# A change to a kernel

A Trainium2 kernel in raw Bass. Each change is traced through the code before it is run; then its result is given, and at the end why.

## The inputs

From the reference program:

~~~python
kernel_name = 'mk_perceiver_d2_seqx_r4_2e2080'
~~~

The reference program's inputs, by name, type and shape:

~~~text
x: float32 [1, 256, 512]
ctx_2048: float32 [1, 4096, 512]
L0_xattn_Wq: float32 [512, 512]
L0_xattn_Wk: float32 [512, 512]
L0_xattn_Wv: float32 [512, 512]
L0_attn_Wq: float32 [512, 512]
L0_attn_bq: float32 [512]
L0_attn_Bq: float32 [16, 512]
L0_attn_Aq: float32 [512, 16]
L0_attn_Wk: float32 [512, 512]
L0_attn_bk: float32 [512]
L0_attn_Bk: float32 [16, 512]
L0_attn_Ak: float32 [512, 16]
L0_attn_Wv: float32 [512, 512]
L0_attn_bv: float32 [512]
L0_attn_Bv: float32 [16, 512]
L0_attn_Av: float32 [512, 16]
L0_attn_Wo: float32 [512, 512]
L0_attn_bo: float32 [512]
L0_attn_Bo: float32 [16, 512]
L0_attn_Ao: float32 [512, 16]
L0_ffn_gate_w: float32 [16, 512]
L0_ffn_w_gate: float32 [16, 512, 352]
L0_ffn_w_up: float32 [16, 512, 352]
L0_ffn_w_down: float32 [16, 352, 512]
L0_ffn_ws_gate: float32 [512, 704]
L0_ffn_ws_up: float32 [512, 704]
L0_ffn_ws_down: float32 [704, 512]
L1_xattn_wq: float32 [512, 512]
L1_xattn_bq: float32 [512]
L1_xattn_wkv: float32 [1024, 512]
L1_xattn_bkv: float32 [1024]
L1_xattn_wp: float32 [512, 512]
L1_xattn_bp: float32 [512]
L1_attn_wq: float32 [512, 512]
L1_attn_wk: float32 [512, 128]
L1_attn_wv: float32 [512, 128]
L1_attn_wo: float32 [512, 512]
L1_ffn_wg: float32 [32, 512]
L1_ffn_w1: float32 [32, 512, 192]
L1_ffn_v1: float32 [32, 512, 192]
L1_ffn_w2: float32 [32, 192, 512]
~~~

## The kernel

This version passes the check below. Parts that the changes do not touch are left out, as marked.

~~~python
from contextlib import ExitStack
import concourse.bass as bass
import numpy as np
from concourse import mybir
F32 = mybir.dt.float32
F32R = mybir.dt.float32r
F16 = mybir.dt.float16
BF16 = mybir.dt.bfloat16
ALU = mybir.AluOpType
ACT = mybir.ActivationFunctionType
AX = mybir.AxisListType.X
P = 128
D = 512
# ... lines 14 to 22 left out
def stage_setup(nc, ctx, A):
# ... lines 24 to 30 left out
    g.neg_half = ctx.enter_context(nc.sbuf_tensor("neg_half", [P, 64], F32))
    g.bank = [ctx.enter_context(nc.psum_tensor(f"bank{i}", [P, 512], F32)) for i in range(8)]
    g.norms = 0
    g.step, g.var_ready, g.rstd_ready, g.normed, g.turned = (
        ctx.enter_context(nc.semaphore("norm_" + n)) for n in ("step", "var_ready", "rstd_ready", "normed", "turned"))
# ... lines 36 to 38 left out
    with nc.semaphore("first_of_stages") as first:
        g.stage_semaphores = range(first.num, 256)
    with nc.Block() as block:
# ... lines 42 to 46 left out
        def _(pool):
            pool.memset(g.ident[:, :], 0.0).then_inc(cleared, 1)
            pool.memset(g.ones[:, :], 1.0)
            pool.memset(g.neg_half[:, :], -0.5)
# ... lines 51 to 56 left out
def stage_layernorm(nc, g, tag):
    with ExitStack() as ctx:
# ... lines 59 to 64 left out
        with nc.Block() as block:
# ... lines 66 to 70 left out
            def _(dve):
# ... lines 72 to 79 left out
                for t in range(NT):
                    dve.tensor_scalar(g.xn[:, t, :], g.x[:, t, :], mv[:, t, 0:1], rstd[:, t:t + 1],
                                      ALU.subtract, ALU.mult).then_inc(g.normed, 1)
# ... lines 83 to 85 left out
            def _(pool):
                pool.wait_ge(g.var_ready, i + 1)
                pool.tensor_tensor(rstd[:, :], veps[:, :], g.neg_half[:, 0:NT], ALU.pow).then_inc(g.rstd_ready, 1)
# ... lines 89 to 98 left out
            def _(act):
                act.wait_ge(g.turned, 2 * i + 2)
                act.activation(g.xnT[:, 2:4, :].rearrange("p c n -> p (c n)"), g.bank[1][:, :], ACT.Copy)
# ... lines 102 to 108 left out
XH = 32
XHD = D // XH
XP = XH // 2
XG = XH // 4
RMS_EPS = 1e-6
def stage_cross0_queries(nc, g, A, q_pad):
    with ExitStack() as ctx:
        def sb(name, shape, dt):
            return ctx.enter_context(nc.sbuf_tensor("q0_" + name, shape, dt))
        def sem(name):
            return ctx.enter_context(nc.semaphore("q0_" + name))
        w = sb("w", [P, NC, D], F32)
        sq = sb("sq", [P, NT, D], F32)
        ss = sb("ss", [P, NT * XH], F32)
        ms = sb("ms", [P, NT * XH], F32)
        rs = sb("rs", [P, NT * XH], F32)
        qn = sb("qn", [P, NT, D], F32)
        stack = sb("stack", [P, NT, XH, 4, XHD], F16)
        w_loaded, projected, squared, summed, powered, step, stacked, turned, qstep, pad_cleared = (
            sem(n) for n in ("w_loaded", "projected", "squared", "summed", "powered", "step", "stacked",
                             "turned", "qstep", "pad_cleared"))
        with nc.Block() as block:
# ... lines 131 to 134 left out
            def _(pool):
# ... lines 136 to 138 left out
                pool.tensor_scalar(ms[:, :], ss[:, :], 1.0 / XHD, RMS_EPS, ALU.mult, ALU.add).then_inc(step, 1)
                pool.wait_ge(step, 1)
                pool.tensor_tensor(rs[:, :], ms[:, :], g.neg_half[:, 0:NT * XH], ALU.pow).then_inc(powered, 1)
            @block.tensor
            def _(pe):
# ... lines 144 to 150 left out
                for p in range(XP):
# ... lines 152 to 159 left out
            def _(act):
# ... lines 161 to 164 left out
                for b in range(4):
                    act.wait_ge(turned, b + 1)
                    v = g.bank[2 + b][:, :].bitcast(F16).rearrange("p (a n) -> p a n", a=4)
                    act.activation(q_pad[0:64, 4 * b:4 * b + 4, 0:L], v[0:64], ACT.Copy)
            @block.vector
            def _(dve):
                for t in range(NT):
                    dve.wait_ge(squared, t + 1)
                    last = dve.tensor_reduce(ss[:, t * XH:(t + 1) * XH],
                                             sq[:, t, :].rearrange("p (h d) -> p h d", d=XHD), AX, ALU.add)
# ... lines 175 to 177 left out
                for t in range(NT):
                    r = rs[:, t * XH:(t + 1) * XH].unsqueeze(2).to_broadcast([P, XH, XHD])
                    dve.tensor_tensor(qn[:, t, :].rearrange("p (h d) -> p h d", d=XHD),
                                      g.bank[t][:, :].rearrange("p (h d) -> p h d", d=XHD), r,
                                      ALU.mult).then_inc(qstep, 1)
                    n += 1
                    dve.wait_ge(qstep, n)
                    q3 = qn[:, t, :].rearrange("p (h d) -> p h d", d=XHD)
                    dve.tensor_scalar(q3, q3, XHD ** -0.5, None, ALU.mult).then_inc(qstep, 1)
# ... lines 187 to 191 left out
                    dve.tensor_tensor(stack[:, t, :, 1, :], q3, stack[:, t, :, 0, :],
                                      ALU.subtract).then_inc(qstep, 1)
# ... lines 194 to 201 left out
def split_weights(nc, g, tag, src, raw, hi, lo, n):
    with ExitStack() as ctx:
# ... lines 204 to 206 left out
        with nc.Block() as block:
# ... lines 208 to 214 left out
            def _(act):
                for i in range(n):
                    act.wait_ge(loaded[i % 2], 16 * (i // 2 + 1))
                    act.activation(hi[:, i, :], raw[:, i % 2, :], ACT.Copy).then_inc(rounded, 1)
            @block.vector
            def _(dve):
                for i in range(n):
                    dve.wait_ge(rounded, i + 1)
                    dve.tensor_tensor(lo[:, i, :], raw[:, i % 2, :], hi[:, i, :].bitcast(F32),
                                      ALU.subtract).then_inc(split, 1)
# ... lines 225 to 228 left out
def stage_cross0(nc, g, A):
    with ExitStack() as ctx:
        def sb(name, shape, dt):
            return ctx.enter_context(nc.sbuf_tensor("x0_" + name, shape, dt))
        def sem(name):
            return ctx.enter_context(nc.semaphore("x0_" + name))
        q_pad = sb("q_pad", [P, XP, 2 * L], F16)
        stage_cross0_queries(nc, g, A, q_pad)
        w_hi = sb("w_hi", [P, NC, 2 * D], F32R)
        w_lo = sb("w_lo", [P, NC, 2 * D], F32R)
        w_raw = sb("w_raw", [P, 2, 2 * D], F32)
        split_weights(nc, g, "x0w_", A["x0_wkvT"], w_raw, w_hi, w_lo, NC)
        ctx_raw = sb("ctx_raw", [P, 2, NC * P], F32)
        ctx_hi = sb("ctx_hi", [P, 2, NC * P], F32R)
        ctx_lo = sb("ctx_lo", [P, 2, NC * P], F32R)
        sq = sb("sq", [P, D], F32)
        ss = sb("ss", [P, XH], F32)
        ms = sb("ms", [P, XH], F32)
        rs = sb("rs", [P, XH], F32)
        kn = sb("kn", [P, D], F32)
        k_stack = sb("k_stack", [P, XH, 4, XHD], F16)
        keysT = sb("keysT", [P, 2, XP, P], F16)
        vals = sb("vals", [P, 2, XH, XHD + 1], F32)
        probs = sb("probs", [P, 4, 2 * L], F32)
        zeros = sb("zeros", [P, 512], BF16)
        oT = sb("oT", [P, XG, L], F32)
# ... lines 255 to 272 stand in the diff
                body(2 * i + 1, 1, True, True)
            body(MT - 2, 0, True, False)
            body(MT - 1, 1, False, False)
        with nc.Block() as block:
            @block.sync
            def _(sp):
                for n in range(2):
                    sp.dma_start(ctx_raw[:, n, :], A["ctxT"][n]).then_inc(ctx_loaded[n], 16)
                with sp.Fori(0, MT // 2 - 1) as i:
                    for u in range(2):
                        sp.wait_ge(ctx_split, 2 * i + u + 1)
                        sp.dma_start(ctx_raw[:, u, :], A["ctxT"][2 * i + u + 2]).then_inc(ctx_loaded[u], 16)
            @block.gpsimd
            def _(pool):
                pool.memset(vals[:, :, :, XHD:XHD + 1], 1.0)
# ... lines 288 to 294 stand in the diff
            def _(pe):
                def project(n, s, c, half):
                    if c == 0 and half == 0:
                        pe.wait_ge(ctx_split, n + 1)
                    a = [b[:, s, c * P:(c + 1) * P] for b in (ctx_hi, ctx_lo)]
                    w = [b[:, c, half * D:(half + 1) * D] for b in (w_hi, w_lo)]
                    last = product3(pe, (k_bank, v_bank)[half][:, :], a, w, c == 0, c == NC - 1)
# ... lines 302 to 310 stand in the diff
                        p = half * (XP // 2) + i
                        last = pe.transpose(bank[:, i * P:(i + 1) * P],
                                            k_stack[:, 2 * p:2 * p + 2, :, :].rearrange("p h s d -> p (h s d)"),
                                            g.ident16[:, :])
                    last.then_inc((turned_a, turned_b)[half], 1)
                def values(T, u, j):
                    pe.wait_ge(probs_ready, 16 * T + j + 1 + SCORE_BANKS)
                    for a in range(2):
                        h = 2 * j + a
                        q, grp = h % 4, h // 4
                        last = pe.matmul(acc[grp // 2][32 * q:32 * q + XHD + 1, (grp % 2) * L:(grp % 2 + 1) * L],
                                         vals[:, u, h, :], probs[:, j % PROB_SLOTS, a * L:(a + 1) * L],
                                         start=False, stop=False, skip_group_check=True)
                    last.then_inc(pv_done, 1)
                pe.wait_ge(consts_ready, 1)
                for b in acc:
                    last = pe.matmul(b[:, :], zeros[:, 0:P], zeros[:, :], start=True, stop=False,
                                     skip_group_check=True)
                for half in range(2):
# ... lines 330 to 342 stand in the diff
                                  stop=True).then_inc(scores_ready, 1)
                        if prep and j in K_AT:
                            project(T + 1, 1 - u, K_AT.index(j), 0)
                        if prep and j in V_AT:
                            project(T + 1, 1 - u, V_AT.index(j), 1)
                        if j >= 2:
                            values(T, u, j - 2)
                    if prep:
# ... lines 351 to 358 stand in the diff
                def square(n):
                    act.wait_ge(k_projected, n + 1)
                    act.activation(sq[:, :], k_bank[:, :], ACT.Square).then_inc(k_squared, 1)
                def take_values(n, s):
                    act.wait_ge(v_projected, n + 1)
                    act.activation(vals[:, s, :, 0:XHD], v_bank[:, :].rearrange("p (h d) -> p h d", d=XHD),
                                   ACT.Copy).then_inc(vals_ready, 1)
                def take_keys(n, s):
                    act.wait_ge(turned_b, n + 1)
                    act.activation(keysT[:, s, XP // 2:XP, :].rearrange("p a n -> p (a n)"),
                                   v_bank[:, :].bitcast(F16), ACT.Copy).then_inc(keys_b_ready, 1)
# ... lines 370 to 376 stand in the diff
                        act.wait_ge(pv_done, 16 * T + j + 1)
                        act.activation(probs[:, j % PROB_SLOTS, :], s_bank[j % 2][:, :],
                                       ACT.Exp).then_inc(probs_ready, 1)
# ... lines 380 to 388 stand in the diff
                def split_ctx(n, s):
                    dve.wait_ge(ctx_loaded[s], 16 * (n // 2 + 1) if isinstance(n, int) else n * 8 + 16 - 8 * s)
                    dve.tensor_copy(ctx_hi[:, s, :], ctx_raw[:, s, :]).then_inc(ctx_hi_ready, 1)
                    dve.wait_ge(ctx_hi_ready, n + 1)
                    dve.tensor_tensor(ctx_lo[:, s, :], ctx_raw[:, s, :], ctx_hi[:, s, :].bitcast(F32),
                                      ALU.subtract).then_inc(ctx_split, 1)
                def stack(n):
                    dve.wait_ge(k_squared, n + 1)
                    dve.tensor_reduce(ss[:, :], sq[:, :].rearrange("p (h d) -> p h d", d=XHD), AX,
                                      ALU.add).then_inc(k_summed, 1)
                    dve.wait_ge(k_summed, n + 1)
# ... lines 400 to 418 stand in the diff
                                    k_bank[:, :].bitcast(F16)).then_inc(keys_a_ready, 1)
                dve.sem_inc(pv_done, PROB_SLOTS)
                for n in range(2):
                    split_ctx(n, n)
                stack(0)
                take_keys(0, 0)
                def body(T, u, prep, split):
                    if split:
                        dve.wait_ge(v_projected, T + 1)
                        split_ctx(T + 2, u)
                    if prep:
                        dve.wait_ge(turned_b, T + 1)
                        stack(T + 1)
                        take_keys(T + 1, 1 - u)
                turns(dve, body)
        with nc.Block() as block:
            @block.scalar
            def _(act):
                for b in range(4):
                    act.activation(oT[:, 2 * b:2 * b + 2, :].rearrange("p a n -> p (a n)"), g.bank[b][:, :],
                                   ACT.Copy).then_inc(oT_ready, 1)
# ... lines 440 to 449 left out
            def _(dve):
                for t in range(NT):
                    dve.wait_ge(oT_turned, t + 1)
                    for i in range(2):
                        v = g.bank[4 + 2 * t + i][:, :].rearrange("p (h d) -> p h d", d=32)
                        dve.reciprocal(rsum[:, t, 16 * i:16 * i + 16], v[:, :, XHD]).then_inc(rsum_ready, 1)
                for t in range(NT):
                    for i in range(2):
                        v = g.bank[4 + 2 * t + i][:, :].rearrange("p (h d) -> p h d", d=32)
                        dve.wait_ge(rsum_ready, 2 * NT)
                        dve.tensor_tensor(o[:, t, i * L:(i + 1) * L].rearrange("p (h d) -> p h d", d=XHD),
                                          v[:, :, 0:XHD],
                                          rsum[:, t, 16 * i:16 * i + 16].unsqueeze(2).to_broadcast([P, 16, XHD]),
                                          ALU.mult).then_inc(o_ready, 1)
                dve.wait_ge(o_ready, 2 * NT)
                dve.tensor_tensor(g.x[:, :, :], g.x[:, :, :], o[:, :, :], ALU.add)
def attention_core(nc, g, tag, pairs, scale, q_of, k_of, pv_of, mask, outT):
    LAG, S_BANKS, SLOTS = 3, 4, 4
    items = pairs * NT
    with ExitStack() as ctx:
        def sb(name, shape, dt):
            return ctx.enter_context(nc.sbuf_tensor(tag + name, shape, dt))
        def sem(name):
            return ctx.enter_context(nc.semaphore(tag + name))
# ... lines 474 to 480 left out
        (scores_ready, masked_ready, peak_ready, shift_ready, exps_ready, inverse_ready, probs_ready, turned,
         probsT_ready, pv_done) = (sem(n) for n in ("scores_ready", "masked_ready", "peak_ready", "shift_ready",
                                                    "exps_ready", "inverse_ready", "probs_ready", "turned",
                                                    "probsT_ready", "pv_done"))
        with nc.Block() as block:
            @block.tensor
            def _(pe):
                def turn(i):
                    pe.wait_ge(probs_ready, i + 1)
                    if i >= 2:
                        pe.wait_ge(probsT_ready, i - 1)
                    for kt in range(NT):
                        for a in range(2):
                            n = kt * 2 + a
                            last = pe.transpose(g.bank[4 + i % 2][:, n * P:(n + 1) * P],
                                                probs[:, i % SLOTS, a, kt * P:(kt + 1) * P], g.ident[:, :])
                    last.then_inc(turned, 1)
# ... lines 498 to 503 left out
                for i in range(items + LAG + 1):
# ... lines 505 to 509 left out
                    if LAG <= i < items + LAG:
                        turn(i - LAG)
# ... lines 512 to 515 left out
            def _(dve):
                def find_shift(i):
                    dve.wait_ge(scores_ready, i + 1)
                    s = g.bank[i % S_BANKS][:, :].rearrange("p (a k) -> p a k", a=2)
                    if mask is not None:
                        if i >= SLOTS:
                            dve.wait_ge(exps_ready, 2 * (i - SLOTS) + 2)
                        dve.tensor_tensor(masked[:, i % SLOTS, :, :], s,
                                          mask[:, i % 2, :].unsqueeze(1).to_broadcast([P, 2, L]),
# ... lines 525 to 529 left out
                    dve.tensor_scalar(shift[:, i, :], peak[:, i, :], -scale, None, ALU.mult).then_inc(shift_ready, 1)
                def divide(i):
# ... lines 532 to 534 left out
                    for a in range(2):
                        last = dve.tensor_scalar(probs[:, i % SLOTS, a, :], probs[:, i % SLOTS, a, :],
                                                 inverse[:, i, a:a + 1], None, ALU.mult)
# ... lines 538 to 546 left out
            def _(act):
# ... lines 548 to 556 left out
                def take(i):
# ... lines 558 to 561 left out
                    act.activation(probsT[:, p % 2, :, :, t * P:(t + 1) * P],
                                   g.bank[4 + t][:, :].rearrange("p (k a n) -> p k a n", k=NT, a=2),
                                   ACT.Copy).then_inc(probsT_ready, 1)
# ... lines 565 to 570 left out
                act.activation(outT[:, 2:4, :].rearrange("p c n -> p (c n)"), g.bank[7][:, :], ACT.Copy)
A_H, A_HD, RANK, LORA = 16, 32, 16, 0.5
def stage_attn0(nc, g, A):
    with ExitStack() as ctx:
        def sb(name, shape, dt):
            return ctx.enter_context(nc.sbuf_tensor("a0_" + name, shape, dt))
        def sem(name):
            return ctx.enter_context(nc.semaphore("a0_" + name))
# ... lines 579 to 587 left out
        w_loaded = [sem("w_loaded_" + n) for n in names]
        down_loaded, up_loaded, low_made, low_cleared, pad_cleared, q_done, k_done, v_done, lowo_made = (
            sem(n) for n in ("down_loaded", "up_loaded", "low_made", "low_cleared", "pad_cleared", "q_done",
                             "k_done", "v_done", "lowo_made"))
        with nc.Block() as block:
# ... lines 593 to 629 left out
            def _(dve):
                dve.wait_ge(low_cleared, 1)
                dve.wait_ge(low_made, 1)
                for n in range(3):
                    dve.tensor_scalar(low[0:RANK, n, :], g.bank[n][0:RANK, 0:L], LORA, None,
                                      ALU.mult).then_inc(lowo_made, 1)
# ... lines 636 to 643 left out
            def _(act):
                act.wait_ge(q_done, 1)
                for b in range(2):
                    act.activation(qT[:, 2 * b:2 * b + 2, :].rearrange("p c n -> p (c n)"), g.bank[4 + b][:, :],
                                   ACT.Copy)
                act.wait_ge(v_done, 1)
                for t in range(NT):
                    act.activation(v[:, t, :], g.bank[t][:, :], ACT.Copy)
# ... lines 652 to 661 left out
        low2, low2_made, out_done = sem("low2"), sem("low2_made"), sem("out_done")
        with nc.Block() as block:
# ... lines 664 to 678 left out
            def _(dve):
                dve.wait_ge(low2, 1)
                dve.tensor_scalar(low[0:RANK, 3, :], g.bank[0][0:RANK, 0:L], LORA, None,
                                  ALU.mult).then_inc(low2_made, 1)
# ... lines 683 to 686 left out
def stage_attn1(nc, g, A):
    with ExitStack() as ctx:
        def sb(name, shape, dt):
            return ctx.enter_context(nc.sbuf_tensor("a1_" + name, shape, dt))
        def sem(name):
            return ctx.enter_context(nc.semaphore("a1_" + name))
# ... lines 693 to 702 left out
        wq_loaded, wk_loaded, wv_loaded, wo_loaded, rows_loaded, v_cleared, mask_cleared, q_done, k_done, v_done = (
            sem(n) for n in ("wq_loaded", "wk_loaded", "wv_loaded", "wo_loaded", "rows_loaded", "v_cleared",
                             "mask_cleared", "q_done", "k_done", "v_done"))
        with nc.Block() as block:
# ... lines 707 to 737 left out
            def _(dve):
                dve.wait_ge(rows_loaded, 16)
                dve.wait_ge(k_done, 1)
                for h in range(B_H):
                    m, j = h // 8, h % 8
                    dve.tensor_scalar(k_pad[:, h, :], g.bank[6 + m // 2][:, (m % 2) * L:(m % 2 + 1) * L],
                                      rows[:, j:j + 1], None, ALU.mult)
            @block.scalar
            def _(act):
                act.wait_ge(q_done, 1)
                for b in range(2):
                    act.activation(qT[:, 2 * b:2 * b + 2, :].rearrange("p c n -> p (c n)"), g.bank[4 + b][:, :],
                                   ACT.Copy, scale=B_HD ** -0.5)
                act.wait_ge(v_cleared, 1)
                act.wait_ge(v_done, 1)
                for t in range(NT):
                    act.activation(v[:, t, :, 1, :], g.bank[t][:, 0:P].rearrange("p (h d) -> p h d", d=B_HD),
                                   ACT.Copy)
# ... lines 756 to 765 left out
        out_done = sem("out_done")
# ... lines 767 to 783 left out
def round_to_grid(dve, src, dst, grid, per_grid, done, count):
    def after(ins):
        nonlocal count
        ins.then_inc(done, 1)
        count += 1
        dve.wait_ge(done, count)
    after(dve.tensor_reduce(grid, src, AX, ALU.max, apply_absolute_value=True))
    after(dve.tensor_scalar(grid, grid, 1.0 / QMAX, 1e-8, ALU.mult, ALU.max))
    after(dve.reciprocal(per_grid, grid))
    after(dve.tensor_scalar(dst, src, per_grid, ROUND, ALU.mult, ALU.add))
    after(dve.tensor_scalar(dst, dst, ROUND + QMAX, ROUND - QMAX, ALU.min, ALU.max))
    after(dve.tensor_scalar(dst, dst, ROUND, grid, ALU.subtract, ALU.mult))
    return count
def stage_cross1(nc, g, A):
    with ExitStack() as ctx:
        def sb(name, shape, dt, c=ctx):
            return c.enter_context(nc.sbuf_tensor("x1_" + name, shape, dt))
        def sem(name):
            return ctx.enter_context(nc.semaphore("x1_" + name))
# ... lines 803 to 809 left out
        with ExitStack() as c1:
# ... lines 811 to 817 left out
            (wq_loaded, wp_loaded, bias_loaded, pads_cleared, grid_step, x_rounded, wq_rounded,
             wp_rounded, x_turned, w_turned, w_copied, x_copied, q_done, q_ready, spread) = (sem(n) for n in (
# ... lines 820 to 822 left out
            with nc.Block() as block:
# ... lines 824 to 833 left out
                def _(dve):
# ... lines 835 to 847 left out
                    for m in range(NC):
                        dve.tensor_scalar(qT[:, m, :], g.bank[2 + m // 2][:, (m % 2) * L:(m % 2 + 1) * L],
                                          bias[:, 0, m:m + 1], Y_HD ** -0.5, ALU.add, ALU.mult).then_inc(q_ready, 1)
# ... lines 851 to 854 left out
                    for j in range(4):
                        r = slice(32 * j, 32 * j + 32)
                        dve.tensor_copy(hi[r, :, j, :], qT[r, :, :]).then_inc(spread, 1)
                    for j in range(4):
                        r = slice(32 * j, 32 * j + 32)
                        dve.wait_ge(spread, j + 1)
                        dve.tensor_tensor(lo[r, :, j, :], qT[r, :, :], hi[r, :, j, :].bitcast(F32), ALU.subtract)
# ... lines 862 to 866 left out
                def _(pe):
# ... lines 868 to 874 left out
                    def turn(w, ready, first):
                        pe.wait_ge(ready, NC)
                        for c in range(NC):
                            for m in range(NC):
                                last = pe.transpose(g.bank[4 + c][:, m * P:(m + 1) * P],
                                                    w[:, m, c * P:(c + 1) * P], g.ident[:, :])
                            last.then_inc(w_turned, 1)
                    turn(wq, wq_rounded, 0)
# ... lines 883 to 890 left out
                    turn(wp, wp_rounded, NC)
                @block.scalar
                def _(act):
                    for b in range(2):
                        act.wait_ge(x_turned, b + 1)
                        act.activation(xqT[:, 2 * b:2 * b + 2, :].rearrange("p c n -> p (c n)"), g.bank[b][:, :],
                                       ACT.Copy).then_inc(x_copied, 1)
                    for i, dst in enumerate((wqT, wpT)):
                        for c in range(NC):
                            act.wait_ge(w_turned, NC * i + c + 1)
                            act.activation(dst[:, c, :], g.bank[4 + c][:, :], ACT.Copy).then_inc(w_copied, 1)
        with ExitStack() as c2:
            w_hi = sb("w_hi", [P, NC, 2 * D], F32R, c2)
            w_lo = sb("w_lo", [P, NC, 2 * D], F32R, c2)
            with nc.sbuf_tensor("x1_w_raw", [P, 2, 2 * D], F32) as w_raw:
# ... lines 906 to 911 left out
            ctx_loaded = [sem("ctx_loaded0"), sem("ctx_loaded1")]
            keys_stored = [sem("keys_stored0"), sem("keys_stored1")]
            ctx_hi_ready, ctx_split, unit_done, unit_taken, keys_hi_ready, scores_ready, scores_read = (
                sem(n) for n in ("ctx_hi_ready", "ctx_split", "unit_done", "unit_taken", "keys_hi_ready",
# ... lines 916 to 923 left out
            with nc.Block() as block:
# ... lines 925 to 943 left out
                def _(pe):
# ... lines 945 to 967 left out
                    def body(k, u, prep, more):
                        pe.wait_ge(keys_hi_ready, 2 * k + 2)
                        for i in range(2 * UNITS * STEPS):
# ... lines 971 to 974 left out
                            if prep:
# ... lines 976 to 979 left out
                def _(act):
                    act.sem_inc(unit_taken, UNITS)
                    def take(n, s, u, w, stored):
# ... lines 983 to 990 left out
                        else:
                            act.activation(vals[:, bass.ds(2 * n + w - 2, 1), :].rearrange("p a n -> p (a n)"),
                                           g.bank[4 + w][:, :], ACT.Copy).then_inc(unit_taken, 1)
                        if w == 2:
                            act.wait_ge(unit_taken, UNITS * n + UNITS + 2)
                            act.activation(keys_hi[:, u, :, s * 2 * P:(s + 1) * 2 * P], keys[:, s, :, :],
                                           ACT.Copy).then_inc(keys_hi_ready, 1)
                    def body(k, u, prep, more):
                        if prep:
# ... lines 1000 to 1008 left out
                def _(dve):
                    def split(n, s, loaded):
# ... lines 1011 to 1013 left out
                        dve.tensor_tensor(ctx_lo[:, s, :, :], ctx_raw[:, s, :, :], ctx_hi[:, s, :, :].bitcast(F32),
                                          ALU.subtract).then_inc(ctx_split, 1)
                    def body(k, u, prep, more):
                        for i in range(32):
                            if prep and i == 1:
                                dve.wait_ge(unit_done, UNITS * (2 * k + 2))
                                split(2 * k + 3, 1, 16 * (k + 2))
                            if more and i == 18:
# ... lines 1022 to 1033 left out
        peak_found, diag_ready, spread_done = sem("peak_found"), sem("diag_ready"), sem("spread_done")
        with ExitStack() as c3:
            peak = sb("peak", [P, NT, Y_H], F32, c3)
            diag = sb("diag", [P, Y_H, NT, P], F32R, c3)
            with nc.Block() as block:
                @block.vector
                def _(dve):
                    dve.tensor_reduce(peak[:, :, :], peaks[:, :, :, :], AX, ALU.max).then_inc(peak_found, 1)
                    dve.wait_ge(peak_found, 1)
                    for h in range(Y_H):
                        for t in range(NT):
                            last = dve.tensor_scalar(diag[:, h, t, :], g.ident[:, :], peak[:, t, h:h + 1], None,
                                                     ALU.mult)
# ... lines 1047 to 1055 left out
                def _(act):
                    for p in range(Y_PAIRS):
                        act.wait_ge(spread_done, p + 1)
                        act.activation(shift[:, 2 * p:2 * p + 2, :].rearrange("p a n -> p (a n)"),
                                       g.bank[p][:, :], ACT.Copy)
        with ExitStack() as c4:
            k_raw = sb("k_raw", [P, 2, NC, P], F32, c4)
# ... lines 1063 to 1069 left out
            k_loaded = [sem("k_loaded0"), sem("k_loaded1")]
            zeros_ready, k_hi_ready, k_split, v_ready, s_ready, s_shifted, probs_ready, pv_done = (
                sem(n) for n in ("zeros_ready", "k_hi_ready", "k_split", "v_ready", "s_ready", "s_shifted",
# ... lines 1073 to 1079 left out
            with nc.Block() as block:
                @block.sync
                def _(sp):
                    def load(i, u):
                        sp.dma_start(k_raw[:, u, :, :], keys_dram[i][:, :, u * P:(u + 1) * P]).then_inc(k_loaded[u], 16)
# ... lines 1085 to 1091 left out
                def _(pool):
# ... lines 1093 to 1097 left out
                    def body(T, u, first, prep):
                        if prep:
# ... lines 1100 to 1103 left out
                def _(dve):
                    def split(T, u, loaded):
                        dve.wait_ge(k_loaded[u], loaded)
                        dve.tensor_copy(k_hi[:, u, :, :], k_raw[:, u, :, :]).then_inc(k_hi_ready, 1)
                        dve.wait_ge(k_hi_ready, T + 1)
                        dve.tensor_tensor(k_lo[:, u, :, :], k_raw[:, u, :, :], k_hi[:, u, :, :].bitcast(F32),
                                          ALU.subtract).then_inc(k_split, 1)
                    def body(T, u, first, prep):
                        for p in range(Y_PAIRS):
# ... lines 1113 to 1115 left out
                            dve.tensor_tensor(shifted[:, p % RING, :], g.bank[p % 4][:, :],
                                              shift[:, 2 * p:2 * p + 2, :].rearrange("p a n -> p (a n)"),
                                              ALU.subtract).then_inc(s_shifted, 1)
                            if prep and p == 1:
# ... lines 1120 to 1124 left out
                def _(act):
                    def body(T, u, first, prep):
# ... lines 1127 to 1135 left out
                def _(pe):
                    def values(n, p, u):
                        pe.wait_ge(probs_ready, n + 1 + RING)
                        for a in range(2):
                            h = 2 * p + a
                            grp, q = h // 4, h % 4
                            cols = slice((grp % 2) * L, (grp % 2 + 1) * L)
# ... lines 1143 to 1150 left out
                    def body(T, u, first, prep):
# ... lines 1152 to 1173 left out
        with ExitStack() as c5:
# ... lines 1175 to 1183 left out
            (bv_loaded, bp_loaded, acc_taken, turned, inverted, divided, biased, step, rounded, o_turned, o_taken,
             projected) = (sem("f_" + n) for n in (
                 "bv_loaded", "bp_loaded", "acc_taken", "turned", "inverted", "divided", "biased", "step",
                 "rounded", "o_turned", "o_taken", "projected"))
            with nc.Block() as block:
# ... lines 1189 to 1193 left out
                def _(act):
                    for dst, b in ((oT, 4), (sT, 6)):
                        for i in range(2):
                            act.activation(dst[:, 2 * i:2 * i + 2, :].rearrange("p a n -> p (a n)"),
                                           g.bank[b + i][:, :], ACT.Copy).then_inc(acc_taken, 1)
                    for b in range(2):
                        act.wait_ge(o_turned, b + 1)
                        act.activation(oqT[:, 2 * b:2 * b + 2, :].rearrange("p c n -> p (c n)"), g.bank[4 + b][:, :],
                                       ACT.Copy).then_inc(o_taken, 1)
# ... lines 1203 to 1227 left out
                def _(dve):
                    n = 0
                    for t in range(NT):
# ... lines 1231 to 1236 left out
                        for j in (0, 2):
                            dve.tensor_tensor(o4[:, :, j:j + 2, :], v4[:, :, j:j + 2, :],
                                              inv[:, t, :, 2 - j:4 - j].unsqueeze(3).to_broadcast([P, 4, 2, Y_HD]),
                                              ALU.mult).then_inc(divided, 1)
# ... lines 1241 to 1252 left out
def stage_moe(nc, g, A, tag, experts, best, hidden, shared, normalise):
    total = experts + shared
    widths = [min(P, hidden - f) for f in range(0, hidden, P)]
    FC = len(widths)
    FULL = sum(w == P for w in widths)
    PAD = 8 - best
    with ExitStack() as ctx:
        def sb(name, shape, dt, c=ctx):
            return c.enter_context(nc.sbuf_tensor(tag + name, shape, dt))
        def sem(name):
            return ctx.enter_context(nc.semaphore(tag + name))
# ... lines 1264 to 1269 left out
        dn_raw = sb("dn_raw", [P, 2, FC, D], F32)
        dn_hi = sb("dn_hi", [P, 2, FC, D], F32R)
        dn_lo = sb("dn_lo", [P, 2, FC, D], F32R)
        with ExitStack() as c1:
# ... lines 1274 to 1278 left out
            gate_loaded, logits_ready, shift_ready, exps_ready, step, x_rounded = (sem(n) for n in (
                "gate_loaded", "logits_ready", "shift_ready", "exps_ready", "step", "x_rounded"))
            with nc.Block() as block:
# ... lines 1282 to 1293 left out
                def _(act):
                    act.activation(x_hi[:, :, :], g.xnT[:, :, :], ACT.Copy).then_inc(x_rounded, 1)
# ... lines 1296 to 1300 left out
                def _(dve):
# ... lines 1302 to 1314 left out
                    last = dve.tensor_scalar(stat[:, :, 0:1], top[:, :, 0:1], -1.0, None, ALU.mult)
# ... lines 1316 to 1318 left out
                    for t in range(NT):
                        s = scores[:, t, 0:experts]
                        after(dve.tensor_scalar(s, s, stat[:, t, 2:3], None, ALU.mult))
                        after(dve.max(top[:, t, :], scores[:, t, :]))
                        after(dve.match_replace(marked[:, t, :], top[:, t, :], scores[:, t, :], -1.0))
                        after(dve.scalar_tensor_tensor(out=route[:, t, 0:experts], in0=marked[:, t, 0:experts],
                                                       scalar=0.0, in1=s, op0=ALU.is_lt, op1=ALU.mult))
                        if normalise:
# ... lines 1327 to 1329 left out
                            after(dve.tensor_scalar(r, r, stat[:, t, 3:4], None, ALU.mult))
                    dve.wait_ge(x_rounded, 1)
                    dve.tensor_tensor(x_lo[:, :, :], g.xnT[:, :, :], x_hi[:, :, :].bitcast(F32), ALU.subtract)
        silu = sb("silu", [P, FC, L], F32)
        h = sb("h", [P, FC, L], F32)
        h_hi = sb("h_hi", [P, 2, FC, L], F32R)
        h_lo = sb("h_lo", [P, 2, FC, L], F32R)
        w_loaded = [sem("w_loaded0"), sem("w_loaded1")]
        gu_rounded, w_rounded, gu_split, w_split, gu_done, silu_ready, h_ready, h_rounded, h_split, y_done, y_added = (
# ... lines 1339 to 1344 stand in the diff
                body(2 * i, 0, True, True)
                body(2 * i + 1, 1, True, True)
            body(total - 2, 0, True, False)
            body(total - 1, 1, False, False)
        with nc.Block() as block:
            @block.sync
            def _(sp):
                def load(e, u):
# ... lines 1353 to 1356 left out
                    if FULL < FC:
# ... lines 1358 to 1364 left out
            def down_parts(b, u):
                yield b[:, u, 0:FULL, :]
                if FULL < FC:
                    yield b[0:widths[-1], u, FULL, :]
            @block.scalar
            def _(act):
                def round_up(u, c):
                    act.activation(gu_hi[:, u, c, :], gu_raw[:, u, c, :], ACT.Copy).then_inc(gu_rounded, 1)
                def round_down(u):
                    for dst, src in zip(down_parts(dn_hi, u), down_parts(dn_raw, u)):
                        last = act.activation(dst, src, ACT.Copy)
                    last.then_inc(w_rounded, 1)
                def activate(e, f):
                    act.wait_ge(gu_done, FC * e + f + 1)
                    act.wait_ge(h_ready, FC * e + f + 1)
                    act.activation(silu[0:widths[f], f, :], gu_bank[f][0:widths[f], 0:L],
                                   ACT.Silu).then_inc(silu_ready, 1)
                for e in range(2):
                    act.wait_ge(w_loaded[e], 16 * LOADS)
                    for c in range(NC):
                        round_up(e, c)
                    round_down(e)
                for f in range(FC):
                    activate(0, f)
                def body(e, u, prep, more):
# ... lines 1390 to 1402 stand in the diff
                turns(act, body)
            @block.vector
            def _(dve):
                def split_up(e, u, c):
                    dve.wait_ge(gu_rounded, NC * e + c + 1)
                    dve.tensor_tensor(gu_lo[:, u, c, :], gu_raw[:, u, c, :], gu_hi[:, u, c, :].bitcast(F32),
                                      ALU.subtract).then_inc(gu_split, 1)
                def split_down(e, u):
                    dve.wait_ge(w_rounded, e + 1)
                    for lo, raw, hi in zip(down_parts(dn_lo, u), down_parts(dn_raw, u), down_parts(dn_hi, u)):
                        last = dve.tensor_tensor(lo, raw, hi.bitcast(F32), ALU.subtract)
                    last.then_inc(w_split, 1)
                def hide(e, u, f):
                    w = widths[f]
                    dve.wait_ge(silu_ready, FC * e + f + 1)
                    dve.tensor_tensor(h[0:w, f, :], silu[0:w, f, :], gu_bank[f][0:w, L:2 * L],
                                      ALU.mult).then_inc(h_ready, 1)
                    dve.wait_ge(h_ready, FC * e + f + 1 + FC)
                    dve.tensor_copy(h_hi[0:w, u, f, :], h[0:w, f, :]).then_inc(h_rounded, 1)
                    dve.wait_ge(h_rounded, FC * e + f + 1)
                    dve.tensor_tensor(h_lo[0:w, u, f, :], h[0:w, f, :], h_hi[0:w, u, f, :].bitcast(F32),
                                      ALU.subtract).then_inc(h_split, 1)
                def add(e, u, t):
                    dve.wait_ge(y_done, 2 * e + t + 1)
                    dve.scalar_tensor_tensor(out=g.x[:, t, :], in0=y_bank[2 * u + t][:, :],
                                             scalar=route[:, t, bass.ds(e, 1)], in1=g.x[:, t, :], op0=ALU.mult,
                                             op1=ALU.add).then_inc(y_added, 1)
                dve.sem_inc(h_ready, FC)
                dve.sem_inc(y_added, 4)
                for e in range(2):
                    for c in range(NC):
                        split_up(e, e, c)
                    split_down(e, e)
                    if e == 0:
# ... lines 1437 to 1450 stand in the diff
                    if more:
                        split_down(e + 2, u)
                turns(dve, body)
            @block.tensor
            def _(pe):
                def up(e, u):
                    for f, w in enumerate(widths):
                        if f == 0:
                            pe.wait_ge(gu_split, NC * e + NC)
                        if not (isinstance(e, int) and e == 0):
                            pe.wait_ge(h_ready, FC * e + f + 1)
                        for half in range(2):
                            o = gu_bank[f][0:w, half * L:(half + 1) * L]
                            at = half * hidden + f * P
# ... lines 1465 to 1468 left out
                def down(e, u):
                    pe.wait_ge(w_split, e + 1)
                    pe.wait_ge(h_split, FC * e + FC)
                    for t in range(NT):
                        pe.wait_ge(y_added, 2 * e + t + 1)
                        for f, w in enumerate(widths):
                            last = product3(pe, y_bank[2 * u + t][:, :],
                                            [b[0:w, u, f, t * P:(t + 1) * P] for b in (h_hi, h_lo)],
                                            [b[0:w, u, f, :] for b in (dn_hi, dn_lo)], f == 0, f == FC - 1)
                        last.then_inc(y_done, 1)
                up(0, 0)
                def body(e, u, prep, more):
                    if prep:
# ... lines 1482 to 1552 left out
~~~

## The check

Each version is built for the chip and then run in the instruction-level simulator with its race detector on. The run must end, and the outputs must be finite and agree with the reference within bounds. A version can fail by a data race, a semaphore race, a deadlock, NaN or inf, wrong values, a read of memory that it has not written, or a refusal by the build. The simulator fills memory that was never written with NaN and refuses most reads of bytes that still belong to an earlier tile.

## Change 1, to the kernel above

~~~diff
--- before.py
+++ after.py
@@ -255,18 +255,20 @@
         rsum = sb("rsum", [P, NT, XH], F32)
         o = sb("o", [P, NT, D], F32)
         ctx_loaded = [sem("ctx_loaded0"), sem("ctx_loaded1")]
+        HP = XP // 2
         (ctx_hi_ready, ctx_split, consts_ready, k_projected, v_projected, k_squared, k_summed, k_ms_ready,
-         k_rs_ready, k_normed, k_hi_ready, k_lo_ready, k_hi_copied, k_stacked, turned_a, turned_b, keys_a_ready,
+         k_rs_ready, k_normed, k_hi_ready, k_lo_ready, k_stacked, turned_a, turned_b, keys_a_ready,
          keys_b_ready, vals_ready, scores_ready, probs_ready, pv_done) = (sem(n) for n in (
              "ctx_hi_ready", "ctx_split", "consts_ready", "k_projected", "v_projected", "k_squared", "k_summed",
-             "k_ms_ready", "k_rs_ready", "k_normed", "k_hi_ready", "k_lo_ready", "k_hi_copied", "k_stacked",
+             "k_ms_ready", "k_rs_ready", "k_normed", "k_hi_ready", "k_lo_ready", "k_stacked",
              "turned_a", "turned_b", "keys_a_ready", "keys_b_ready", "vals_ready", "scores_ready",
              "probs_ready", "pv_done"))
         oT_ready, oT_turned, rsum_ready, o_ready = (sem(n) for n in ("oT_ready", "oT_turned", "rsum_ready",
                                                                     "o_ready"))
         acc, s_bank, k_bank, v_bank = g.bank[0:4], g.bank[4:6], g.bank[6], g.bank[7]
         SCORE_BANKS, PROB_SLOTS = 2, 4
-        K_AT, V_AT = (0, 1, 2, 3), (6, 8, 10, 12)
+        K_AT, V_AT = (0, 1, 2, 3), (8, 10, 12, 14)
+        TURN_B = 4
         def turns(eng, body):
             with eng.Fori(0, MT // 2 - 1) as i:
                 body(2 * i, 0, True, True)
@@ -288,7 +290,9 @@
                 pool.memset(zeros[:, :], 0.0).then_inc(consts_ready, 1)
                 def rms(n):
                     pool.wait_ge(k_ms_ready, n + 1)
-                    pool.tensor_tensor(rs[:, :], ms[:, :], g.neg_half[:, 0:XH], ALU.pow).then_inc(k_rs_ready, 1)
+                    for half in range(2):
+                        hs = slice(half * XH // 2, (half + 1) * XH // 2)
+                        pool.tensor_tensor(rs[:, hs], ms[:, hs], g.neg_half[:, hs], ALU.pow).then_inc(k_rs_ready, 1)
                 rms(0)
                 turns(pool, lambda T, u, prep, split: rms(T + 1) if prep else None)
             @block.tensor
@@ -302,9 +306,8 @@
                     if c == NC - 1:
                         last.then_inc((k_projected, v_projected)[half], 1)
                 def turn(n, half):
-                    if half == 0:
-                        pe.wait_ge(k_stacked, n + 1)
-                    else:
+                    pe.wait_ge(k_stacked, 2 * n + 1 + half)
+                    if half:
                         pe.wait_ge(vals_ready, n + 1)
                     bank = (k_bank, v_bank)[half][:, :].bitcast(F16)
                     for i in range(XP // 2):
@@ -330,13 +333,14 @@
                     for c in range(NC):
                         project(0, 0, c, half)
                 turn(0, 0)
-                turn(0, 1)
                 def body(T, u, prep, split):
                     for j in range(XP):
                         if j == 0:
                             pe.wait_ge(keys_a_ready, T + 1)
                             pe.wait_ge(vals_ready, T + 1)
-                        if j == V_AT[0] or j == XP // 2:
+                        if j == TURN_B:
+                            turn(T, 1)
+                        if j == XP // 2:
                             pe.wait_ge(keys_b_ready, T + 1)
                         pe.wait_ge(probs_ready, 16 * T + j + 1)
                         pe.matmul(s_bank[j % 2][:, :], keysT[:, u, j, :], q_pad[:, j, :], start=True,
@@ -351,8 +355,6 @@
                         turn(T + 1, 0)
                     values(T, u, XP - 2)
                     values(T, u, XP - 1)
-                    if prep:
-                        turn(T + 1, 1)
                 turns(pe, body)
             @block.scalar
             def _(act):
@@ -370,7 +372,6 @@
                 act.sem_inc(probs_ready, SCORE_BANKS)
                 square(0)
                 take_values(0, 0)
-                take_keys(0, 0)
                 def body(T, u, prep, split):
                     for j in range(XP):
                         act.wait_ge(scores_ready, 16 * T + j + 1)
@@ -380,9 +381,10 @@
                         if prep and j == 4:
                             act.wait_ge(k_summed, T + 1)
                             square(T + 1)
+                        if j == TURN_B:
+                            take_keys(T, u)
                     if prep:
                         take_values(T + 1, 1 - u)
-                        take_keys(T + 1, 1 - u)
                 turns(act, body)
             @block.vector
             def _(dve):
@@ -400,19 +402,21 @@
                     dve.tensor_scalar(ms[:, :], ss[:, :], 1.0 / XHD, RMS_EPS, ALU.mult,
                                       ALU.add).then_inc(k_ms_ready, 1)
                     k3 = kn[:, :].rearrange("p (h d) -> p h d", d=XHD)
-                    dve.wait_ge(k_rs_ready, n + 1)
-                    dve.tensor_tensor(k3, k_bank[:, :].rearrange("p (h d) -> p h d", d=XHD),
-                                      rs[:, :].unsqueeze(2).to_broadcast([P, XH, XHD]),
-                                      ALU.mult).then_inc(k_normed, 1)
-                    dve.wait_ge(k_normed, n + 1)
-                    dve.tensor_copy(k_stack[:, :, 0, :], k3).then_inc(k_hi_ready, 1)
-                    dve.wait_ge(k_hi_ready, n + 1)
-                    dve.tensor_tensor(k_stack[:, :, 2, :], k3, k_stack[:, :, 0, :],
-                                      ALU.subtract).then_inc(k_lo_ready, 1)
-                    dve.tensor_copy(k_stack[:, :, 1, :], k_stack[:, :, 0, :]).then_inc(k_hi_copied, 1)
-                    dve.wait_ge(k_lo_ready, n + 1)
-                    dve.wait_ge(k_hi_copied, n + 1)
-                    dve.tensor_copy(k_stack[:, :, 3, :], k_stack[:, :, 2, :]).then_inc(k_stacked, 1)
+                    bank3 = k_bank[:, :].rearrange("p (h d) -> p h d", d=XHD)
+                    for half in range(2):
+                        hs = slice(half * XH // 2, (half + 1) * XH // 2)
+                        count = 2 * n + 1 + half
+                        dve.wait_ge(k_rs_ready, count)
+                        dve.tensor_tensor(k3[:, hs], bank3[:, hs],
+                                          rs[:, hs].unsqueeze(2).to_broadcast([P, XH // 2, XHD]),
+                                          ALU.mult).then_inc(k_normed, 1)
+                        dve.wait_ge(k_normed, count)
+                        dve.tensor_copy(k_stack[:, hs, 0, :], k3[:, hs]).then_inc(k_hi_ready, 1)
+                        dve.wait_ge(k_hi_ready, count)
+                        dve.tensor_tensor(k_stack[:, hs, 2, :], k3[:, hs], k_stack[:, hs, 0, :],
+                                          ALU.subtract).then_inc(k_lo_ready, 1)
+                        dve.wait_ge(k_lo_ready, count)
+                        dve.tensor_copy(k_stack[:, hs, 1::2, :], k_stack[:, hs, 0::2, :]).then_inc(k_stacked, 1)
                 def take_keys(n, s):
                     dve.wait_ge(turned_a, n + 1)
                     dve.tensor_copy(keysT[:, s, 0:XP // 2, :].rearrange("p a n -> p (a n)"),
@@ -1339,6 +1343,7 @@
             sem(n) for n in ("gu_rounded", "w_rounded", "gu_split", "w_split", "gu_done", "silu_ready", "h_ready",
                              "h_rounded", "h_split", "y_done", "y_added"))
         LOADS = 3 if FULL < FC else 2
+        AHEAD = {2: ((0, 1, 2), (3,)), 3: ((0, 1), (2,), (3,))}[FC]
         gu_bank, y_bank = g.bank[0:FC], g.bank[4:8]
         def turns(eng, body):
             with eng.Fori(0, total // 2 - 1) as i:
@@ -1390,13 +1395,12 @@
                     if more:
                         act.wait_ge(w_loaded[u], 8 * LOADS * (e - u) + 32 * LOADS)
                         act.wait_ge(gu_done, FC * e + FC)
-                        for c in range(2):
-                            round_up(u, c)
                     for f in range(FC):
+                        if more:
+                            for c in AHEAD[f]:
+                                round_up(u, c)
                         if prep:
                             activate(e + 1, f)
-                        if more and f < 2:
-                            round_up(u, 2 + f)
                     if more:
                         act.wait_ge(y_done, 2 * e + 2)
                         round_down(u)
@@ -1437,14 +1441,12 @@
                         for f in range(FC):
                             hide(0, 0, f)
                 def body(e, u, prep, more):
-                    if more:
-                        for c in range(2):
-                            split_up(e + 2, u, c)
                     for f in range(FC):
+                        if more:
+                            for c in AHEAD[f]:
+                                split_up(e + 2, u, c)
                         if prep:
                             hide(e + 1, 1 - u, f)
-                        if more and f < 2:
-                            split_up(e + 2, u, 2 + f)
                     for t in range(NT):
                         dve.wait_ge(y_added, 2 * e + t + 3)
                         add(e, u, t)
~~~

### Trace

1. Hunks in order. (a) The semaphore `k_hi_copied` is dropped, `V_AT` becomes (8, 10, 12, 14), `TURN_B = 4` is new, and `HP` is unused in the printed lines. (b) Pool `rms` writes `rs` in two halves, giving two `k_rs_ready` increments per unit. (c) PE `turn` waits `k_stacked` at 2n+1+half. (d) PE runs `turn(T, 1)` at j == 4 of body T instead of ahead of it. (e) The trailing `turn(T + 1, 1)` goes. (f) ACT's `take_keys(0, 0)` before the loop goes; (g) ACT now calls `take_keys(T, u)` at j == 4. (h) DVE `stack` processes `k_bank` and `k_stack` in two halves of 16 heads. (i)-(k) In the MoE, `AHEAD` regroups `round_up` on ACT and `split_up` on DVE.

2. Removed semaphore. `k_hi_copied` ordered the copy of slot 1 before the final increment. The new `k_stack[:, hs, 1::2, :]` copy writes slots 1 and 3 in one instruction, after waits on `k_hi_ready` and `k_lo_ready` at `count`, so both sources (slots 0 and 2) have landed. Source and destination slots are disjoint. Shape is [P, 16, 2, 16] on both sides, and the operands are F16 in SBUF with partitions in dim 0. This closes.

3. Pool halves. With XH = 32, `half * XH // 2` gives 0 and 16, so the slices are 0:16 and 16:32. `rms(n)` raises `k_rs_ready` to 2n+1 and 2n+2, and DVE waits on exactly those counts. Could unit n+1 overwrite `rs` while unit n reads it? Pool waits `k_ms_ready` at n+2, which DVE raises only in `stack(n + 1)`, after it has waited `k_normed` at 2n+2 for both reads. It closes there.

4. `turn(T, 1)` moved to j == 4: v_bank. It waits `vals_ready` T+1, so ACT's `take_values(T)` has finished reading `v_bank`. It then writes `v_bank`, and `take_keys(T, u)` reads it after `turned_b` T+1. The next writer is `project(T + 1, 1 - u, 0, 1)` at j = 8. At the top of j = 8 (XP // 2 = 8) stands `pe.wait_ge(keys_b_ready, T + 1)`, ahead of the project. V_AT = 14 is the last chunk, so `v_projected` rises inside the body. Order holds for T = 0, a middle trip, and the last body, where prep is False and `turn(T, 1)` still runs.

5. Can the move deadlock? At j = 4 PE needs `k_stacked` 2T+2. DVE raises it in `stack(T)`, which ran in the prelude or in body T-1, and which needs `turned_b` T (body T-1, j = 4), `k_projected` T+1 through ACT's `square`, and Pool. ACT at j = 4 does `exp`, then `square(T + 1)` needing `k_projected` T+2 (PE j = 3), then waits `turned_b` T+1, already issued by PE before the score of j = 4. PE's later score waits run only two items ahead of ACT, and nothing PE needs before the j = 4 turn comes from later in ACT. No cycle appears.

6. `k_stack` reuse. `stack(T + 1)` follows `dve.wait_ge(turned_b, T + 1)`, so both turns of unit T have read it. While `turn(n, 0)` reads p = 0..7, heads 0..15, DVE may be writing heads 16..31; these are disjoint bytes in `k_stack`. That buffer closes.

7. `k_bank` is also shared by those two. What does `turn(n, 0)` write? `bank = (k_bank, v_bank)[half][:, :].bitcast(F16)`, with `bank[:, i * P:(i + 1) * P]` for i = 0..7: F16 columns 0..1023, 2048 bytes, the entire `k_bank`. When may it start? After `pe.wait_ge(k_stacked, 2 * n + 1 + half)`, with half = 0: value 2n+1, for n = 0 the value 1.

8. Who raises `k_stacked` to 2n+1? DVE's last copy of half 0. What does DVE do next? In half 1 it waits `k_rs_ready` 2n+2 and issues `dve.tensor_tensor(k3[:, hs], bank3[:, hs], ...)` with hs = 16:32. `bank3` is `k_bank`, so this reads fp32 columns 256..511, bytes 1024..2047. Transposes i = 4..7 write F16 columns 512..1023, exactly bytes 1024..2047.

9. Does anything order that read before those writes? PE waits only on 2n+1, which is raised before the read is issued. `k_normed` 2n+2 is waited by DVE alone. The second `k_stacked` is awaited only by `turn(n, 1)`, later on PE. In the reverse direction, DVE does not wait `turned_a` until `take_keys(n, s)`, after `stack`. For n = 0: `turn(0, 0)` follows project(0, ...) in the prelude, needs `k_stacked` >= 1, and runs beside DVE's half 1. In body T, `turn(T + 1, 0)` repeats it. So a PE write and a DVE read of the same bytes of one PSUM bank have no order. The Trainium skill's PSUM page also says a TensorE write and a VectorE access to the same bank and quadrant at once collide, even at different columns. Earlier, one `k_stacked` after the whole read covered this; that cover is gone.

10. Could the numbers be saved by timing? DVE's read is next in its queue once the half-0 copy is issued, and PE may start as the semaphore arrives. The race detector goes by ordering, and none exists, whatever the timing. If PE wins, the keys of heads 16..31 come out wrong as well.

11. MoE, briefly. For FC = 2 the groups are (0,1,2) and (3); for FC = 3 they are (0,1), (2), (3). Each c appears once, in ascending order, so `gu_rounded` NC*e+c+1 matches on DVE. ACT's `round_up` stays behind `gu_done` FC*e+FC and `w_loaded`. At f = 0 ACT rounds before `activate(e + 1, 0)`, and DVE splits before `hide(e + 1, ., 0)`: the same order on both, so no cycle. `AHEAD` has FC entries. FC itself depends on `hidden`, whose callers are left out; another value would raise a KeyError, which cannot be settled from the printed lines.

12. Weighing. The moved second turn, the half counts and the MoE regrouping are ordered by printed waits. The early first turn is not: `turn(n, 0)` overwrites the whole `k_bank` after `k_stacked` 2n+1 while DVE's half 1 has still to read its upper half. This holds from unit 0 on every schedule. The forecast is a data race on `k_bank` between the PE transposes and the DVE multiply, met before any output is compared.

Verdict before the run: it fails with a data race (chance of passing: 4 in 100).

### Result

The version failed with a data race.

~~~text
PsumBankConflict: PSUM bank conflict (core 0): DVE READ(bank6) and the earlier PE WRITE(bank6) both use PSUM bank 6, partitions 0-31, and nothing orders them: the earlier instruction is PE instruction #84 and engine DVE is only synchronized with PE instructions through #64.
Prior Instruction I-392 :  PE Matmult out=[dt.float16@bank6_set+896:[[1024, 128], [1, 128]]] in=[dt.float16@ident16_set:[[128, 128], [1, 128]], dt.float16@x0_k_stack_set+896:[[2048, 128], [1, 128]]] start_tensor_calc=True stop_tensor_calc=True is_transpose=True tile_size=(128, 128) tile_position=(0, 0)  update:S[x0_turned_a]++1
Current Instruction I-1301 : DVE TensorTensor wait:S[x0_k_rs_ready]>=2 out=[dt.float32@x0_kn_set+256:[[512, 128], [1, 256]]] in=[dt.float32@bank6_set+256:[[512, 128], [1, 256]], dt.float32@x0_rs_set+16:[[32, 128], [1, 16], [0, 16]]] op=AluOpType.mult  update:S[x0_k_normed]++1
~~~

## Trying a fix

Step 9 found it. PE #84 is a `turn(0, 0)` transpose at F16 column 896; the DVE multiply, waiting `x0_k_rs_ready` >= 2, reads fp32 columns 256..511 of bank 6. PE must also wait for that multiply's `k_normed`; this keeps the early turn.

~~~diff
--- before.py
+++ after.py
@@ -308,4 +308,5 @@
                 def turn(n, half):
                     pe.wait_ge(k_stacked, 2 * n + 1 + half)
+                    pe.wait_ge(k_normed, 2 * n + 2)
                     if half:
                         pe.wait_ge(vals_ready, n + 1)
~~~

`k_normed` reaches 2n+2 only when the second multiply has read `k_bank`; DVE's later copies of that unit touch only SBUF. The next increment follows the counted ones on DVE, so no semaphore race arises. That multiply waits for nothing from this turn, so no cycle. The wait is redundant for half 1. A hidden fault in the moved second turn or the regrouped MoE remains the main risk, and a small one. Chance of passing: 89 in 100.

The patched version passed the check.

The pass confirms that the wait on `k_normed` closes the fault and that no second one shows in the simulator; the patched version was not run on a chip. It cures the fault. Given up is the overlap of `turn(n, 0)` with the second multiply; that with the later `k_stack` copies remains allowed. The forecast's "DVE's later copies of that unit touch only SBUF" is too wide: the copy in `take_keys` reads `k_bank`, ordered by `dve.wait_ge(turned_a, n + 1)`.

## Why change 1 failed

The deciding rule comes from code and message: a write by one engine and a read by another in one PSUM bank and the same 32 partitions need an order, and nothing orders this pair. Before, one `k_stacked` followed the single full-width read, so no transpose could start early.

A run on a chip could go wrong too (none was made): the bytes overlap, and the Trainium skill's PSUM page calls a simultaneous TensorE write and VectorE read of one bank and quadrant a hardware error with wrong read data.

The trace in hindsight. The forecast was right. Step 8 decided it by placing the half-1 multiply after the first `k_stacked` and equating bytes 1024..2047 with the transposes i = 4..7; step 9 showed no wait between them. The result settles the race of steps 7 to 9 for unit 0. The patched version keeps the moved turn, the Pool halves and the MoE regrouping, and its pass supports steps 2 to 6 and 11 in the simulator only; no run tested those hunks alone. Step 11's doubt over other values of `FC` rested on left-out callers; the build got past it. Step 10's wrong keys were not seen: the run stopped before any output was compared.

To carry over. When one completion count is split into halves so that a consumer starts early, check every buffer the early consumer writes, not only the one it reads: here the first half's transposes cover the whole PSUM bank that the second half still reads.
